# A change to a kernel

A Trainium2 kernel in Tile for eight cores. Each change is traced through the code before it is run; then its result is given, and at the end why.

## The reference

~~~python
import numpy as np
import jax
import jax.numpy as jnp
def _softmax(x, axis=-1):
    return jax.nn.softmax(x, axis=axis)
def _gelu(x):
    return jax.nn.gelu(x, approximate=True)
def _silu(x):
    return jax.nn.silu(x)
def _sigmoid(x):
    return jax.nn.sigmoid(x)
def _layernorm(x, axis=-1, eps=1e-05):
    m = jnp.mean(x, axis=axis, keepdims=True)
    v = jnp.var(x, axis=axis, keepdims=True)
    return (x - m) / jnp.sqrt(v + eps)
def _scatter_add(tgt, idx, src, axis=0):
    return tgt.at[idx].add(src)
def _segment_sum(src, seg, n):
    return jax.ops.segment_sum(src, seg, n)
kernel_name = 'mk_seq_postln_d1_jaxref_r8_f4a712'
def setup_float32(seed: int=0):
    np.random.seed(seed)
    _w = jnp.asarray
    def _L0_attn_setup():
        import jax, jax.numpy as jnp
        import numpy as np
        B, T, DM = (2, 256, 128)
        DH = 128
        NH = DM // DH
        ROTARY_BASE = 10000.0
        def fractional_rope(x, base):
            dh = x.shape[-1]
            rot, skip = jnp.split(x, 2, axis=-1)
            width = rot.shape[-1]
            half = width // 2
            t = rot.shape[-2]
            positions = jnp.arange(t)[:, None]
            dims = jnp.arange(half)
            ang_freqs = jnp.power(base, -dims / half)[None, :]
            radians = positions * ang_freqs
            cos = jnp.cos(radians).astype(x.dtype)
            sin = jnp.sin(radians).astype(x.dtype)
            even, odd = jnp.split(rot, 2, axis=-1)
            r_even = even * cos - odd * sin
            r_odd = even * sin + odd * cos
            return jnp.concatenate([r_even, r_odd, skip], axis=-1)
        key = jax.random.key(0)
        ks = jax.random.split(key, 5)
        scale = (1.0 / DM) ** 0.5
        x = jax.random.normal(ks[0], (B, T, DM), dtype=jnp.float32)
        wq = jax.random.normal(ks[1], (NH, DM, DH), dtype=jnp.float32) * scale
        wk = jax.random.normal(ks[2], (NH, DM, DH), dtype=jnp.float32) * scale
        wv = jax.random.normal(ks[3], (NH, DM, DH), dtype=jnp.float32) * scale
        wo = jax.random.normal(ks[4], (NH * DH, DM), dtype=jnp.float32) * (1.0 / (NH * DH)) ** 0.5
        return {'x': x, 'wq': wq, 'wk': wk, 'wv': wv, 'wo': wo}
    _L0_attn_in = _L0_attn_setup()
    def _L0_ffn_setup():
        import jax, jax.numpy as jnp
        import numpy as np
        def _binarize(w):
            alpha = jax.lax.stop_gradient(jnp.mean(jnp.abs(w), axis=1, keepdims=True))
            bw = alpha * jnp.sign(w)
            return w + jax.lax.stop_gradient(bw - w)
        key = jax.random.key(0)
        k1, k2, k3, k4, k5 = jax.random.split(key, 5)
        D, H = (128, 512)
        x = jax.random.normal(k1, (64, 196, D), dtype=jnp.float32)
        w1 = jax.random.normal(k2, (H, D), dtype=jnp.float32) * 0.02
        b1 = jax.random.normal(k3, (H,), dtype=jnp.float32) * 0.02
        w2 = jax.random.normal(k4, (D, H), dtype=jnp.float32) * 0.02
        b2 = jax.random.normal(k5, (D,), dtype=jnp.float32) * 0.02
        return {'x': x, 'w1': w1, 'b1': b1, 'w2': w2, 'b2': b2}
    _L0_ffn_in = _L0_ffn_setup()
    _d = {'L0_attn_x': _L0_attn_in['x'], 'L0_attn_wq': _L0_attn_in['wq'], 'L0_attn_wk': _L0_attn_in['wk'], 'L0_attn_wv': _L0_attn_in['wv'], 'L0_attn_wo': _L0_attn_in['wo'], 'L0_ffn_w1': _L0_ffn_in['w1'], 'L0_ffn_b1': _L0_ffn_in['b1'], 'L0_ffn_w2': _L0_ffn_in['w2'], 'L0_ffn_b2': _L0_ffn_in['b2']}
    _x0 = _d['L0_attn_x']
    _d['L0_attn_x'] = jax.random.normal(jax.random.fold_in(jax.random.key(0), 1), (8, 1024, 128), dtype=_x0.dtype)
    del _x0
    return _d
def reference_float32(L0_attn_x, L0_attn_wq, L0_attn_wk, L0_attn_wv, L0_attn_wo, L0_ffn_w1, L0_ffn_b1, L0_ffn_w2, L0_ffn_b2):
    def _L0_attn_ref(x, wq, wk, wv, wo):
        import jax, jax.numpy as jnp
        import numpy as np
        B, T, DM = (2, 256, 128)
        DH = 128
        NH = DM // DH
        ROTARY_BASE = 10000.0
        def fractional_rope(x, base):
            dh = x.shape[-1]
            rot, skip = jnp.split(x, 2, axis=-1)
            width = rot.shape[-1]
            half = width // 2
            t = rot.shape[-2]
            positions = jnp.arange(t)[:, None]
            dims = jnp.arange(half)
            ang_freqs = jnp.power(base, -dims / half)[None, :]
            radians = positions * ang_freqs
            cos = jnp.cos(radians).astype(x.dtype)
            sin = jnp.sin(radians).astype(x.dtype)
            even, odd = jnp.split(rot, 2, axis=-1)
            r_even = even * cos - odd * sin
            r_odd = even * sin + odd * cos
            return jnp.concatenate([r_even, r_odd, skip], axis=-1)
        b, t, dm = x.shape
        q = jnp.einsum('btd,hdk->bhtk', x, wq)
        k = jnp.einsum('btd,hdk->bhtk', x, wk)
        v = jnp.einsum('btd,hdk->bhtk', x, wv)
        q = fractional_rope(q, ROTARY_BASE)
        k = fractional_rope(k, ROTARY_BASE)
        inv_sqrt_dh = DH ** (-0.5)
        q = q * inv_sqrt_dh
        k = k * inv_sqrt_dh
        s = jnp.einsum('bhik,bhjk->bhij', q, k)
        i = jnp.arange(t)[:, None]
        j = jnp.arange(t)[None, :]
        mask = jnp.less(i, j).astype(s.dtype)
        s = s - 1e+30 * mask
        p = jax.nn.softmax(s, axis=-1)
        o = jnp.einsum('bhij,bhjv->bihv', p, v)
        o = jnp.reshape(o, (b, t, NH * DH))
        return jnp.einsum('bto,od->btd', o, wo)
    def _L0_ffn_ref(x, w1, b1, w2, b2):
        import jax, jax.numpy as jnp
        import numpy as np
        def _binarize(w):
            alpha = jax.lax.stop_gradient(jnp.mean(jnp.abs(w), axis=1, keepdims=True))
            bw = alpha * jnp.sign(w)
            return w + jax.lax.stop_gradient(bw - w)
        bw1 = _binarize(w1)
        h = jnp.einsum('bsd,hd->bsh', x, bw1) + b1
        h = jax.nn.gelu(h, approximate=False)
        bw2 = _binarize(w2)
        out = jnp.einsum('bsh,dh->bsd', h, bw2) + b2
        return out
    x = L0_attn_x
    x = _layernorm(x + _L0_attn_ref(x, L0_attn_wq, L0_attn_wk, L0_attn_wv, L0_attn_wo), axis=-1)
    x = _layernorm(x + _L0_ffn_ref(x, L0_ffn_w1, L0_ffn_b1, L0_ffn_w2, L0_ffn_b2), axis=-1)
    return x
_drawn_inputs = setup_float32
def setup_float32(seed=0):
    import zlib
    import numpy as np
    out = dict(_drawn_inputs(seed))
    spreads = {}
    factors = {'L0_attn_wq': 6.157, 'L0_attn_wk': 6.087, 'L0_ffn_b1': 8.0, 'L0_ffn_b2': 2.786}
    for name, (base, spread) in spreads.items():
        noise = np.random.default_rng([zlib.crc32(name.encode()), seed]).standard_normal(out[name].shape)
        drawn = base * np.exp(spread * noise) if base else spread * noise
        out[name] = jnp.asarray(drawn.astype(out[name].dtype))
    for name, factor in factors.items():
        out[name] = (out[name] * factor).astype(out[name].dtype)
    return out
def setup_inputs():
    return {k: jnp.asarray(v).astype(jnp.bfloat16) for k, v in setup_float32(0).items()}
def reference(**inputs):
    out = reference_float32(**{k: v.astype(jnp.float32) for k, v in inputs.items()})
    return jax.tree.map(lambda v: v.astype(jnp.bfloat16), out)
~~~

## The kernel

This version passes the check below.

~~~python
import numpy as np
import concourse.bass as bass
import concourse.tile as tile
from concourse import mybir
from concourse.libnrt import (
    CoreAddress,
    get_dma_mask_from_physical,
    logical_to_physical_core_id,
)
F32 = mybir.dt.float32
BF = mybir.dt.bfloat16
ACTF = mybir.ActivationFunctionType
ALU = mybir.AluOpType
AX = mybir.AxisListType
T, D, H = 1024, 128, 512
NB = T // 128
CH = [(0, 256), (256, 256), (512, 256), (768, 256)]
SC = 1.0 / 128.0
RMAX = 1e25
def input_shard_spec():
    return {"L0_attn_x": (("core_a", "core_b", "hbm"), None, None)}
def _tables():
    import ml_dtypes
    bf = ml_dtypes.bfloat16
    freqs = np.power(10000.0, -np.arange(32) / 32.0)
    rad = np.arange(T)[None, :] * freqs[:, None]
    c, s = np.cos(rad), np.sin(rad)
    cos = np.concatenate([c, c, c, c], axis=0)
    sin = np.concatenate([-s, s, -s, s], axis=0)
    rope = np.stack([cos, sin], axis=1).astype(bf)
    return rope
def kernel(tc, ins, outs):
    nc = tc.nc
    E = mybir.EngineType
    rope_np = _tables()
    rope_d = nc.inline_tensor(rope_np, name="ropetab")
    with (
        tc.sbuf_pool(name="cst", bufs=1) as cst,
        tc.sbuf_pool(name="wrk", bufs=4) as wrk,
        tc.psum_pool(name="ps", bufs=1) as ps,
    ):
        recv = [cst.tile([128, 8, tn // 128, D], BF, name=f"recv{i}") for i, (_, tn) in enumerate(CH)]
        with tc.manual_schedule(engines={E.PE, E.DVE, E.Activation, E.Pool, E.SP}):
            k = _Kernel(tc, nc, ins, outs[0], cst, wrk, ps, recv, rope_d)
            k.load()
            with tc.collective(replica_groups=[list(range(8))], shared_outs=[r[:] for r in recv], sems=len(CH) + 1) as cc:
                k.cc = cc
                k.run()
class _Kernel:
    def __init__(self, tc, nc, ins, out, cst, wrk, ps, recv, rope_d):
        self.tc, self.nc, self.ins, self.out = tc, nc, ins, out
        self.cst, self.wrk, self.ps, self.recv = cst, wrk, ps, recv
        self.rope_d = rope_d
        self.z, self.mv, self.rs = {}, {}, {}
        self.pab, self.P = {}, {}
        self.bufs = {}
    def sb(self, name, shape, dt=BF):
        t = self.cst.tile(shape, dt, name=name)
        setattr(self, name, t)
        return t
    def obank(self, name):
        return self.ps.tile([128, 512], F32, tag="o", bufs=2, name=name)
    def buf(self, name, shape, dt):
        if name not in self.bufs:
            self.bufs[name] = self.cst.tile(shape, dt, name=name)
        return self.bufs[name]
    def mid(self, name, dt=F32):
        return self.ps.tile([128, 512], dt, tag="mid", bufs=6, name=name)
    def load(self):
        nc, ins, sb = self.nc, self.ins, self.sb
        ones = sb("ones", [128, 128])
        nc.vector.memset(ones[:], 1.0)
        warm = sb("warm", [128, 512])
        nc.vector.memset(warm[:], 0.0)
        nhalf = sb("nhalf", [128, 8], F32)
        nc.vector.memset(nhalf[:], -0.5)
        x, xf = sb("x", [128, NB, D]), sb("xf", [128, 4, D])
        xr = ins["L0_attn_x"].rearrange("o (n p) d -> p (o n) d", p=128)
        xfr = ins["L0_attn_x"].rearrange("o (c p n) d -> p (o c) n d", c=2, p=128)[:, 0]
        wqk = sb("wqk", [128, 4, 64])
        rope = sb("rope", [128, 2, T])
        wv, wo = sb("wv", [128, 128]), sb("wo", [128, 128])
        w1, w2 = sb("w1", [128, 4, 128]), sb("w2", [128, 512])
        b1, b2 = sb("b1", [128, 4]), sb("b2", [128, 1])
        nc.sync.dma_start(out=xf[:], in_=xfr)
        nc.scalar.dma_start(out=wqk[:, 0:4:3, :], in_=ins["L0_attn_wq"][0].rearrange("m (a e) -> m a e", a=2))
        nc.sync.dma_start(out=wqk[:, 1:3, :], in_=ins["L0_attn_wk"][0].rearrange("m (a e) -> m a e", a=2))
        nc.scalar.dma_start(out=rope[:, 0, 0:512], in_=self.rope_d[:, 0, 0:512])
        nc.sync.dma_start(out=rope[:, 1, 0:512], in_=self.rope_d[:, 1, 0:512])
        nc.sync.dma_start(out=x[:, 4:8, :], in_=xr[:, 4:8, :])
        nc.sync.dma_start(out=wv[:], in_=ins["L0_attn_wv"][0])
        nc.sync.dma_start(out=wo[:], in_=ins["L0_attn_wo"][:, :])
        nc.sync.dma_start(out=rope[:, :, 512:1024], in_=self.rope_d[:, :, 512:1024])
        nc.sync.dma_start(out=b1[:], in_=ins["L0_ffn_b1"].rearrange("(p c) -> p c", c=4))
        nc.sync.dma_start(out=b2[:], in_=ins["L0_ffn_b2"].rearrange("(d o) -> d o", o=1))
        nc.sync.dma_start(out=x[:, 0:4, :], in_=xr[:, 0:4, :])
        for n, sh in (("xT", [128, T]), ("QT", [128, T]), ("KT", [128, T]), ("V", [128, NB, 132]), ("x1T", [128, T]),
                      ("G", [128, 4, T]), ("wsw", [128, 2, 64]), ("wvT", [128, 128]), ("wvo", [128, 128]), ("cen", [128, 128]), ("cen2", [128, 128]),
                      ("s1", [128, 4, 128]), ("s2", [128, 512]), ("w1T", [128, 4, 128]), ("w2T", [128, 4, 128]),
                      ("ident", [128, 128]), ("mask", [128, 128]), ("maskT", [128, 128]), ("zero", [128, 128]), ("b2m", [128, 128]),
                      ("b2r", [128, 128]), ("junk", [128, 512])):
            sb(n, sh)
        self.C = self.cen[:]
        sb("a1", [128, 4], F32)
        sb("b1f", [128, 4], F32)
        sb("a2", [128, 1], F32)
        sb("b2f", [128, 1], F32)
        sb("rl", [128, 8], F32)
        sb("rlc", [128, 8], F32)
        sb("ok", [128, 8])
        sb("flag", [1, 1], mybir.dt.int32)
        sb("PT", [128, NB, T])
        self.y = [sb(f"y{i}", [128, tn // 128, D]) for i, (_, tn) in enumerate(CH)]
        g = nc.gpsimd
        g.affine_select(out=self.ident[:], in_=ones[:], pattern=[[-1, 128]], compare_op=ALU.is_equal, fill=0.0, base=0, channel_multiplier=1)
        g.dma_start(out=w1[:], in_=ins["L0_ffn_w1"].rearrange("(p c) d -> p c d", c=4))
        g.dma_start(out=w2[:], in_=ins["L0_ffn_w2"][:, :])
        g.memset(self.zero[:], 0.0)
        g.memset(self.b2r[:], 0.0)
        g.affine_select(out=self.mask[:], in_=self.zero[:], pattern=[[-1, 128]], compare_op=ALU.is_ge, fill=-1e30, base=0, channel_multiplier=1)
        g.affine_select(out=self.maskT[:], in_=self.zero[:], pattern=[[1, 128]], compare_op=ALU.is_ge, fill=-1e30, base=0, channel_multiplier=-1)
        g.tensor_scalar(out=self.C, in0=self.ident[:], scalar1=-1.0 / 128, scalar2=None, op0=ALU.add)
        g.memset(self.V[:, :, 128:129], 1.0)
        g.tensor_copy(self.wsw[:, :, 0:32], wqk[:, 0:2, 32:64])
        g.tensor_copy(self.wsw[:, :, 32:64], wqk[:, 0:2, 0:32])
    def copy(self, eng, dst, src):
        {"a": self.nc.scalar.copy, "v": self.nc.vector.tensor_copy, "g": self.nc.gpsimd.tensor_copy}[eng](dst, src)
    def xtrans(self, c):
        p = self.mid(f"xT_p{c}", BF)
        for k in range(4):
            self.nc.tensor.transpose(p[:, k * 128:(k + 1) * 128], self.xf[:, k, :] if c == 0 else self.x[:, c * 4 + k, :], self.ident[:])
        self.P["xT", c] = p
    def xtcopy(self, c):
        p = self.P["xT", c]
        if c == 0:
            src = p[:].rearrange("d (n p) -> d p n", n=4)
            dst = self.xT[:, 0:512].rearrange("d (p n) -> d p n", n=4)
            self.copy("a", dst[:, 0:72, :], src[:, 0:72, :])
            self.copy("v", dst[:, 72:128, :], src[:, 72:128, :])
        else:
            self.copy("v", self.xT[:, 512:1024], p[:])
    def projmm(self, c):
        nc = self.nc
        xs = self.xT[:, c * 512:(c + 1) * 512]
        a, b, pc = self.mid(f"pa{c}"), self.mid(f"pb{c}"), self.mid(f"pc{c}")
        mms = [(a, self.wqk[:, 0:2, :]), (b, self.wsw[:, :, :]), (pc, self.wqk[:, 2:4, :])]
        for p, w in mms if c == 0 else mms[2:] + mms[:2]:
            nc.tensor.matmul(p[:], lhsT=w, rhs=xs, start=True, stop=True)
        t = self.wrk.tile([128, 2, 512], BF, name="t12", bufs=2)
        self.pab[c] = (a, b, pc, t)
    def ropemul(self, c, u):
        cs = slice(c * 512, (c + 1) * 512)
        self.nc.vector.tensor_tensor(out=self.pab[c][3][:, u, :], in0=self.pab[c][u][:, 0:512], in1=self.rope[:, u, cs], op=ALU.mult)
    def ropeadd(self, c, eng, dst, p0):
        t = self.pab[c][3]
        eng.tensor_tensor(out=dst[0:64, c * 512:(c + 1) * 512], in0=t[p0:p0 + 64, 0, :], in1=t[p0:p0 + 64, 1, :], op=ALU.add)
    def skip(self, c, u, eng="a"):
        cs = slice(c * 512, (c + 1) * 512)
        dst = (self.KT, self.QT)[u]
        (self.nc.scalar.copy if eng == "a" else self.nc.vector.tensor_copy)(dst[64:128, cs], self.pab[c][2][u * 64:u * 64 + 64, :])
    def wv_trans(self):
        p = self.mid("wT_p", BF)
        self.nc.tensor.transpose(p[:, 0:128], self.wv[:], self.ident[:])
        self.nc.scalar.copy(self.wvT[:], p[:, 0:128])
    def wvo_mm(self):
        p = self.mid("wvo_p")
        self.nc.tensor.matmul(p[:, 0:128], lhsT=self.wvT[:], rhs=self.wo[:], start=True, stop=True)
        self.nc.scalar.copy(self.wvo[:], p[:, 0:128])
    def vproj(self, c):
        pv = self.mid(f"pv{c}")
        for k in range(4):
            b = c * 4 + k
            self.nc.tensor.matmul(pv[:, k * 128:(k + 1) * 128], lhsT=self.xT[:, b * 128:(b + 1) * 128], rhs=self.wvo[:], start=True, stop=True)
        self.P["v", c] = pv
    def vcopy(self, c, eng):
        self.copy(eng, self.V[:, c * 4:(c + 1) * 4, 0:128], self.P["v", c][:].rearrange("p (k d) -> p k d", k=4))
    def w_load_prep(self):
        nc, g = self.nc, self.nc.gpsimd
        nc.scalar.activation(self.s1[:], self.w1[:], ACTF.Sign)
        nc.scalar.activation(self.s2[:], self.w2[:], ACTF.Sign)
        nc.scalar.activation(self.junk[:], self.w2[:], ACTF.Abs, accum_out=self.a2[:])
        nc.vector.tensor_reduce(out=self.a1[:], in_=self.w1[:], axis=AX.X, op=ALU.add, apply_absolute_value=True)
        g.tensor_scalar(out=self.a1[:], in0=self.a1[:], scalar1=1.0 / 128, scalar2=None, op0=ALU.mult)
        g.tensor_tensor(out=self.s1[:], in0=self.s1[:], in1=self.a1[:].unsqueeze(2).to_broadcast([128, 4, 128]), op=ALU.mult)
        g.tensor_scalar(out=self.a2[:], in0=self.a2[:], scalar1=1.0 / 512, scalar2=None, op0=ALU.mult)
        g.tensor_scalar(out=self.cen2[:], in0=self.cen[:], scalar1=self.a2[:, 0:1], scalar2=None, op0=ALU.mult)
        g.tensor_copy(self.b1f[:], self.b1[:])
        g.tensor_copy(self.b2f[:], self.b2[:])
        g.tensor_tensor(out=self.b2m[:], in0=self.zero[:], in1=self.b2f[:].to_broadcast([128, 128]), op=ALU.add)
    def w1_trans(self):
        p = self.P["w1"] = self.mid("w1T_p", BF)
        for k in range(4):
            self.nc.tensor.transpose(p[:, k * 128:(k + 1) * 128], self.s1[:, k, :], self.ident[:])
    def w2_trans(self):
        p = self.P["w2"] = self.mid("w2T_p")
        s2v = self.s2[:].rearrange("d (p c) -> d c p", c=4)
        for k in range(4):
            self.nc.tensor.matmul(p[:, k * 128:(k + 1) * 128], lhsT=s2v[:, k, :], rhs=self.cen2[:], start=True, stop=True)
    def b2_cen(self):
        p = self.P["b2"] = self.mid("b2_p")
        self.nc.tensor.matmul(p[:, 0:128], lhsT=self.b2m[:], rhs=self.C, start=True, stop=True)
    def probs(self, c, j):
        nc = self.nc
        q0 = max(c * 512, j * 128)
        n = (c + 1) * 512 - q0
        st = self.mid(f"st{c}_{j}")
        diag = j >= c * 4
        nc.tensor.matmul(st[:, 0:n], lhsT=self.KT[:, j * 128:(j + 1) * 128], rhs=self.QT[:, q0:q0 + n], start=True, stop=not diag)
        if diag:
            nc.tensor.matmul(st[:, 0:128], lhsT=self.ident[:], rhs=self.maskT[:], start=False, stop=True)
        self.P["st", c, j] = (st, q0, n)
    def exps(self, c, j):
        st, q0, n = self.P["st", c, j]
        self.nc.scalar.activation(self.PT[:, j, q0:q0 + n], st[:, 0:n], ACTF.Exp, scale=SC)
    def values(self, pr, exact=False, us=(0, 1)):
        nc = self.nc
        if 0 in us:
            O = (self.mid(f"xO{pr}") if exact else self.obank(f"O{pr}"))[:, 0:264].rearrange("p (u d) -> p u d", u=2)
            self.P["O", pr] = O
        O = self.P["O", pr]
        for u in us:
            b = pr * 2 + u
            for j in range(b + 1):
                nc.tensor.matmul(O[:, u, 0:129], lhsT=self.PT[:, j, b * 128:(b + 1) * 128], rhs=self.V[:, j, 0:129], start=(j == 0), stop=(j == b))
    def resid(self, pr):
        self.recip(pr)
        self.merge(pr)
    def recip(self, pr):
        O = self.P["O", pr]
        self.nc.vector.reciprocal(self.rl[:, pr * 2:pr * 2 + 2], O[:, :, 128:129].rearrange("p u o -> p (u o)"))
    def merge(self, pr):
        nc = self.nc
        O = self.P["O", pr]
        z = self.z[pr] = self.buf(f"z{pr}", [128, 2, 128], BF)
        for u in range(2):
            b = pr * 2 + u
            nc.vector.scalar_tensor_tensor(out=z[:, u, :], in0=O[:, u, 0:128], scalar=self.rl[:, b:b + 1], in1=self.x[:, b, :], op0=ALU.mult, op1=ALU.add)
    def stat1(self, pr):
        self.bn1(pr)
        self.var1(pr)
    def bn1(self, pr):
        nc = self.nc
        st6 = self.buf(f"st6{pr}", [128, 2, 6], F32)
        self.P["st6", pr] = st6
        mv = self.mv[pr] = self.buf(f"mv{pr}", [128, 2, 2], F32)
        for u in range(2):
            nc.vector.bn_stats(st6[:, u, :], self.z[pr][:, u, :])
    def var1(self, pr):
        nc = self.nc
        st6, mv = self.P["st6", pr], self.mv[pr]
        for u in range(2):
            nc.vector.bn_aggr(mv[:, u, :], st6[:, u, :])
        rs = self.rs[pr] = self.buf(f"rs{pr}", [128, 2], F32)
        nc.gpsimd.tensor_scalar(out=rs[:], in0=mv[:, :, 1], scalar1=1e-5, scalar2=None, op0=ALU.add)
        nc.gpsimd.tensor_tensor(out=rs[:], in0=rs[:], in1=self.nhalf[:, 0:2], op=ALU.pow)
    def norm1(self, pr, eng=None, us=(0, 1)):
        eng = eng or self.nc.vector
        x1 = self.P["x1", pr] = self.buf(f"x1{pr}", [128, 2, 128], BF)
        for u in us:
            eng.tensor_scalar(out=x1[:, u, :], in0=self.z[pr][:, u, :], scalar1=self.mv[pr][:, u, 0:1], scalar2=self.rs[pr][:, u:u + 1], op0=ALU.subtract, op1=ALU.mult)
    def xpose1(self, pr):
        p = self.P["xp", pr] = self.mid(f"xp{pr}", BF)
        for u in range(2):
            self.nc.tensor.transpose(p[:, u * 128:(u + 1) * 128], self.P["x1", pr][:, u, :], self.ident[:])
    def x1copy(self, pr, eng):
        self.copy(eng, self.x1T[:, pr * 256:(pr + 1) * 256], self.P["xp", pr][:, 0:256])
    def guard_clamp(self):
        self.nc.gpsimd.tensor_scalar(out=self.rlc[:], in0=self.rl[:], scalar1=1.0 / RMAX, scalar2=RMAX, op0=ALU.max, op1=ALU.min)
    def guard_ok(self):
        self.nc.vector.tensor_tensor(out=self.ok[:], in0=self.rlc[:], in1=self.rl[:], op=ALU.is_equal)
    def guard_count(self):
        p = self.P["cnt"] = self.mid("cnt_p")
        for b in range(NB):
            self.nc.tensor.matmul(p[:, 0:1], lhsT=self.ones[:], rhs=self.ok[:, b:b + 1], start=(b == 0), stop=(b == NB - 1))
    def guard_flag(self):
        self.nc.vector.tensor_scalar(out=self.flag[:], in0=self.P["cnt"][0:1, 0:1], scalar1=float(T), scalar2=None, op0=ALU.not_equal)
    def guard_load(self):
        self.redo = self.nc.values_load(self.flag[0:1, 0:1])
    def finish(self):
        with self.tc.If(self.redo != 0, preferred_fallthrough_block=False) as cmp:
            self.exact()
        with cmp.Else():
            self.tail()
    def exact(self):
        for pr in range(4):
            self.exact_probs(pr * 2)
            self.exact_probs(pr * 2 + 1)
            self.values(pr, exact=True)
            self.resid(pr)
            self.stat1(pr)
            self.norm1(pr)
            self.xpose1(pr)
            self.x1copy(pr, "v")
        for ci in range(4):
            self.ffn1(ci)
            self.gelu(ci)
            self.ffn2(ci, again=True)
            self.stat2(ci)
            self.norm2(ci)
            self.send(ci)
    def tail(self):
        self.cc.rebase()
        self.send(0)
        self.pow2(1)
        self.stat2(2)
        self.norm2(1)
        self.send(1)
        self.stat2(3)
        self.norm2(2)
        self.send(2)
        self.norm2(3)
        self.send(3)
    def exact_probs(self, b):
        nc = self.nc
        qs = slice(b * 128, (b + 1) * 128)
        groups = [(j0, min(j0 + 4, b + 1)) for j0 in range(0, b + 1, 4)]
        nm = self.buf(f"nm{b % 2}", [128, 2], F32)
        for gi, (j0, j1) in enumerate(groups):
            n = (j1 - j0) * 128
            S = self.mid(f"S{b}_{gi}")
            last = j1 == b + 1
            nc.tensor.matmul(S[:, 0:n], lhsT=self.QT[:, qs], rhs=self.KT[:, j0 * 128:j1 * 128], start=True, stop=not last)
            if last:
                nc.tensor.matmul(S[:, n - 128:n], lhsT=self.ident[:], rhs=self.mask[:], start=False, stop=True)
            nc.vector.tensor_reduce(out=nm[:, gi:gi + 1], in_=S[:, 0:n], axis=AX.X, op=ALU.max, negate=True)
        if len(groups) == 2:
            nc.vector.tensor_tensor(out=nm[:, 0:1], in0=nm[:, 0:1], in1=nm[:, 1:2], op=ALU.min)
        dg = self.buf(f"dg{b % 2}", [128, 128], BF)
        nc.vector.tensor_scalar(out=dg[:], in0=self.ident[:], scalar1=nm[:, 0:1], scalar2=None, op0=ALU.mult)
        for j0, j1 in groups:
            n = j1 - j0
            st = self.mid(f"xst{b}_{j0}")
            for j in range(j0, j1):
                js = slice((j - j0) * 128, (j - j0 + 1) * 128)
                nc.tensor.matmul(st[:, js], lhsT=self.KT[:, j * 128:(j + 1) * 128], rhs=self.QT[:, qs], start=(j == j0), stop=False)
                if j == b:
                    nc.tensor.matmul(st[:, js], lhsT=self.ident[:], rhs=self.maskT[:], start=False, stop=False)
            nc.tensor.matmul(st[:, 0:n * 128], lhsT=self.ones[:], rhs=dg[:].unsqueeze(1).to_broadcast([128, n, 128]), start=False, stop=True)
            nc.scalar.activation(self.PT[:, j0:j1, qs], st[:, 0:n * 128].rearrange("p (j q) -> p j q", q=128), ACTF.Exp, scale=SC)
    def ffn1(self, ci):
        t0, tn = CH[ci]
        for half in range(2):
            hp = self.P["h", ci, half] = self.mid(f"h{ci}_{half}")
            for q in range(2):
                self.nc.tensor.matmul(hp[:, q * tn:(q + 1) * tn], lhsT=self.w1T[:, half * 2 + q, :], rhs=self.x1T[:, t0:t0 + tn], start=True, stop=True)
    def gelu(self, ci):
        t0, tn = CH[ci]
        for cp in range(4):
            hp = self.P["h", ci, cp // 2]
            q = cp % 2
            self.nc.scalar.activation(self.G[:, cp, t0:t0 + tn], hp[:, q * tn:(q + 1) * tn], ACTF.Gelu, bias=self.b1f[:, cp:cp + 1])
    def ffn2(self, ci, again=False, ns=None):
        nc = self.nc
        t0, tn = CH[ci]
        nb = tn // 128
        xv = self.x1T[:, t0:t0 + tn].rearrange("d (p n) -> d n p", n=nb)
        if ci < 2 and not again and ns != (1,):
            self.P["fb", ci] = self.obank(f"f{ci}")
        f = self.P["f", ci] = self.P["fb", ci]
        for n in ns or range(nb):
            fs = f[:, n * 128:(n + 1) * 128]
            nc.tensor.matmul(fs, lhsT=xv[:, n, :], rhs=self.C, start=True, stop=False)
            nc.tensor.matmul(fs, lhsT=self.ones[:], rhs=self.b2r[:], start=False, stop=False)
            for cp in range(4):
                gv = self.G[:, cp, t0:t0 + tn].rearrange("h (p n) -> h n p", n=nb)
                nc.tensor.matmul(fs, lhsT=gv[:, n, :], rhs=self.w2T[:, cp, :], start=False, stop=(cp == 3))
    def stat2(self, ci):
        self.bn2(ci)
        self.pow2(ci)
    def bn2(self, ci):
        nc = self.nc
        t0, tn = CH[ci]
        nb = tn // 128
        f = self.P["f", ci]
        st6 = self.buf(f"st6b{ci}", [128, 4, 6], F32)
        mvs = self.buf(f"mvs{ci}", [128, 4, 2], F32)
        for n in range(nb):
            nc.vector.bn_stats(st6[:, n, :], f[:, n * 128:(n + 1) * 128])
        for n in range(nb):
            nc.vector.bn_aggr(mvs[:, n, :], st6[:, n, :])
        self.P["mvs", ci] = mvs
    def pow2(self, ci):
        nc = self.nc
        nb = CH[ci][1] // 128
        mvs = self.P["mvs", ci]
        rs4 = self.P["r", ci] = self.buf(f"rs4{ci}", [128, 4], F32)
        nc.gpsimd.tensor_scalar(out=rs4[:, 0:nb], in0=mvs[:, 0:nb, 1], scalar1=1e-5, scalar2=None, op0=ALU.add)
        nc.gpsimd.tensor_tensor(out=rs4[:, 0:nb], in0=rs4[:, 0:nb], in1=self.nhalf[:, 0:nb], op=ALU.pow)
    def norm2(self, ci):
        t0, tn = CH[ci]
        nb = tn // 128
        self.nc.vector.tensor_tensor(out=self.y[ci][:], in0=self.P["f", ci][:, 0:tn].rearrange("p (n d) -> p n d", n=nb), in1=self.P["r", ci][:, 0:nb].unsqueeze(2).to_broadcast([128, nb, 128]), op=ALU.mult)
    def send(self, ci):
        t0, tn = CH[ci]
        _send(self.tc, self.nc, self.cc, self.cc.sems[ci], self.cc.sems[len(CH)], self.recv[ci], self.y[ci], self.out, t0, tn)
    def keep_warm(self, n):
        p = self.mid("idle_p")
        for i in range(n):
            self.nc.tensor.matmul(p[:], lhsT=self.warm[:, 0:128], rhs=self.warm[:], start=True, stop=True)
    def run(self):
        nc = self.nc
        wp = self.mid("warm_p")
        for i in range(4):
            nc.tensor.matmul(wp[:], lhsT=self.warm[:, 0:128], rhs=self.warm[:], start=True, stop=True)
        v, g = nc.vector, nc.gpsimd
        self.xtrans(0)
        nc.tensor.matmul(wp[:], lhsT=self.warm[:, 0:128], rhs=self.warm[:], start=True, stop=True)
        self.xtcopy(0)
        self.w_load_prep()
        self.projmm(0)
        self.ropemul(0, 0)
        self.ropemul(0, 1)
        self.xtrans(1)
        self.skip(0, 0)
        self.wv_trans()
        self.xtcopy(1)
        self.skip(0, 1)
        self.ropeadd(0, v, self.QT, 0)
        self.ropeadd(0, v, self.KT, 64)
        self.wvo_mm()
        self.projmm(1)
        self.skip(1, 1)
        self.ropemul(1, 0)
        self.ropemul(1, 1)
        self.ropeadd(1, g, self.KT, 64)
        self.ropeadd(1, v, self.QT, 0)
        self.probs(0, 0)
        self.exps(0, 0)
        self.vproj(0)
        self.probs(0, 1)
        self.exps(0, 1)
        self.vcopy(0, "a")
        self.w1_trans()
        self.probs(0, 2)
        self.exps(0, 2)
        self.probs(0, 3)
        self.exps(0, 3)
        self.probs(1, 0)
        self.exps(1, 0)
        self.skip(1, 0, "v")
        self.copy("v", self.w1T[:], self.P["w1"][:].rearrange("p (k d) -> p k d", k=4))
        self.probs(1, 1)
        self.exps(1, 1)
        self.values(0)
        self.resid(0)
        self.probs(1, 2)
        self.exps(1, 2)
        self.stat1(0)
        self.probs(1, 3)
        self.exps(1, 3)
        self.values(1)
        self.resid(1)
        self.probs(1, 4)
        self.exps(1, 4)
        self.stat1(1)
        self.vproj(1)
        self.vcopy(1, "a")
        for j in range(5, 8):
            self.probs(1, j)
            self.exps(1, j)
        self.w2_trans()
        self.copy("a", self.w2T[:], self.P["w2"][:].rearrange("p (k d) -> p k d", k=4))
        self.b2_cen()
        self.norm1(0)
        self.copy("v", self.b2r[0:1, :], self.P["b2"][0:1, 0:128])
        self.norm1(1, g, us=(0,))
        self.values(2)
        self.recip(2)
        self.xpose1(0)
        self.x1copy(0, "v")
        self.merge(2)
        self.norm1(1, v, us=(1,))
        self.values(3, us=(0,))
        self.ffn1(0)
        self.gelu(0)
        self.values(3, us=(1,))
        self.stat1(2)
        self.recip(3)
        self.xpose1(1)
        self.x1copy(1, "v")
        self.merge(3)
        self.guard_clamp()
        self.ffn1(1)
        self.gelu(1)
        self.bn1(3)
        self.norm1(2)
        self.var1(3)
        self.ffn2(0)
        self.guard_ok()
        self.xpose1(2)
        self.guard_count()
        self.x1copy(2, "v")
        self.ffn1(2)
        self.gelu(2)
        self.ffn2(1, ns=(0,))
        self.guard_flag()
        self.stat2(0)
        self.norm1(3)
        self.xpose1(3)
        self.ffn2(1, ns=(1,))
        self.guard_load()
        self.x1copy(3, "v")
        self.ffn1(3)
        self.gelu(3)
        for ci in (2, 3):
            self.P["fb", ci] = self.mid(f"f{ci}")
            self.ffn2(ci)
        self.norm2(0)
        self.bn2(1)
        self.finish()
def _send(tc, nc, cc, sem, sent, recv, y, out, t0, tn):
    nb = tn // 128
    for arm in tc.SwitchCoreId([mybir.EngineType.Pool, mybir.EngineType.SP], n=128):
        rank = arm.logical % 8
        base = arm.logical - rank
        node = arm.node_id_4
        def phys(r):
            return logical_to_physical_core_id(base + r, node)
        dst = CoreAddress.from_physical(phys(0))
        if rank != 0:
            mask = get_dma_mask_from_physical(phys(rank), phys(0))
            cc.remote_dma(
                recv[:, rank, :, :], y[:], remote_sem=sem, pid=dst.pnc, routing_id=dst.rid,
                dma_engine_mask=mask, local_sem=sent,
            )
            if t0 == CH[-1][0]:
                cc.wait_inc(sent, len(CH) * mask.bit_count(), block_collective=True)
        else:
            inc = sum(get_dma_mask_from_physical(phys(r), phys(0)).bit_count() for r in range(1, 8))
            o = out[:, t0:t0 + tn, :].rearrange("r (p n) d -> p r (n d)", n=nb)
            nc.sync.dma_start(out=o[:, 0, :], in_=y[:].rearrange("p n d -> p (n d)"))
            if t0 == 0:
                cc.wait_entry_barrier(synchronizes=[])
            cc.wait_inc(sem, inc, acquire=[recv[:]])
            nc.sync.dma_start(out=o[:, 1:8, :], in_=recv[:, 1:8, :, :].rearrange("p r n d -> p r (n d)"))
~~~

## The check

Each version is built for the chip and then run in the instruction-level simulator with its race detector on. The run must end, and the outputs must be finite and agree with the reference within bounds. A version can fail by a data race, a semaphore race, a deadlock, NaN or inf, wrong values, a read of memory that it has not written, or a refusal by the build. The simulator fills memory that was never written with NaN and refuses most reads of bytes that still belong to an earlier tile. Tile gives a tile its slot at its first write; tiles of one tag take their slots in the order in which the code first writes them, while other ready work may be reordered; a deadlock over slots is found when the kernel is built.

## Change 1, to the kernel above

~~~diff
--- before.py
+++ after.py
@@ -54,18 +54,23 @@
         self.z, self.mv, self.rs = {}, {}, {}
         self.pab, self.P = {}, {}
         self.bufs = {}
+        self.no = self.nm = 0
+        self.banks = [ps.tile([128, 512], F32, name=f"bank{i}")[:] for i in range(8)]
     def sb(self, name, shape, dt=BF):
         t = self.cst.tile(shape, dt, name=name)
         setattr(self, name, t)
         return t
     def obank(self, name):
-        return self.ps.tile([128, 512], F32, tag="o", bufs=2, name=name)
+        self.no += 1
+        return self.banks[6 + self.no % 2]
     def buf(self, name, shape, dt):
         if name not in self.bufs:
             self.bufs[name] = self.cst.tile(shape, dt, name=name)
         return self.bufs[name]
     def mid(self, name, dt=F32):
-        return self.ps.tile([128, 512], dt, tag="mid", bufs=6, name=name)
+        self.nm += 1
+        b = self.banks[self.nm % 6]
+        return b if dt == F32 else b.bitcast(dt)
     def load(self):
         nc, ins, sb = self.nc, self.ins, self.sb
         ones = sb("ones", [128, 128])
@@ -126,19 +131,23 @@
     def copy(self, eng, dst, src):
         {"a": self.nc.scalar.copy, "v": self.nc.vector.tensor_copy, "g": self.nc.gpsimd.tensor_copy}[eng](dst, src)
     def xtrans(self, c):
-        p = self.mid(f"xT_p{c}", BF)
+        if c == 0:
+            self.P["xT", 0] = [self.mid(f"xT_p0{h}", BF) for h in range(2)]
+            for k in range(4):
+                p = self.P["xT", 0][k // 2]
+                self.nc.tensor.transpose(p[:, k % 2 * 128:(k % 2 + 1) * 128], self.xf[:, k, :], self.ident[:])
+            return
+        p = self.P["xT", c] = self.mid(f"xT_p{c}", BF)
         for k in range(4):
-            self.nc.tensor.transpose(p[:, k * 128:(k + 1) * 128], self.xf[:, k, :] if c == 0 else self.x[:, c * 4 + k, :], self.ident[:])
-        self.P["xT", c] = p
+            self.nc.tensor.transpose(p[:, k * 128:(k + 1) * 128], self.x[:, c * 4 + k, :], self.ident[:])
     def xtcopy(self, c):
         p = self.P["xT", c]
         if c == 0:
-            src = p[:].rearrange("d (n p) -> d p n", n=4)
-            dst = self.xT[:, 0:512].rearrange("d (p n) -> d p n", n=4)
-            self.copy("a", dst[:, 0:72, :], src[:, 0:72, :])
-            self.copy("v", dst[:, 72:128, :], src[:, 72:128, :])
+            dst = self.xT[:, 0:512].rearrange("d (p n) -> d n p", n=4)
+            for h in range(2):
+                self.copy("va"[h], dst[:, h * 2:h * 2 + 2, :], p[h][:, 0:256].rearrange("d (n p) -> d n p", n=2))
         else:
-            self.copy("v", self.xT[:, 512:1024], p[:])
+            self.copy("v", self.xT[:, 512:1024], p[:, 0:512])
     def projmm(self, c):
         nc = self.nc
         xs = self.xT[:, c * 512:(c + 1) * 512]
@@ -438,7 +447,7 @@
         self.probs(1, 0)
         self.exps(1, 0)
         self.skip(1, 0, "v")
-        self.copy("v", self.w1T[:], self.P["w1"][:].rearrange("p (k d) -> p k d", k=4))
+        self.copy("v", self.w1T[:], self.P["w1"][:, 0:512].rearrange("p (k d) -> p k d", k=4))
         self.probs(1, 1)
         self.exps(1, 1)
         self.values(0)
@@ -459,7 +468,7 @@
             self.probs(1, j)
             self.exps(1, j)
         self.w2_trans()
-        self.copy("a", self.w2T[:], self.P["w2"][:].rearrange("p (k d) -> p k d", k=4))
+        self.copy("a", self.w2T[:], self.P["w2"][:, 0:512].rearrange("p (k d) -> p k d", k=4))
         self.b2_cen()
         self.norm1(0)
         self.copy("v", self.b2r[0:1, :], self.P["b2"][0:1, 0:128])
~~~

### Trace

1. Hunks in the diff's order.
 - `__init__`: adds counters `self.no` and `self.nm`, and `self.banks`, eight [128,512] F32 PSUM tiles held for the whole kernel.
 - `obank`: returns bank 6 + no%2; the tag "o" is gone.
 - `mid`: returns bank nm%6, bitcast for BF; the tag "mid" with six slots is gone.
 - `xtrans`: chunk 0 now takes two mids of two transposes each; chunk 1 still takes one.
 - `xtcopy`: one copy per half, DVE then ACT; chunk 1 reads `p[:, 0:512]`.
 - `w1T` copy: reads columns 0:512.
 - `w2T` copy: reads columns 0:512 of an F32 bank.

2. Space and names. Eight tiles of 128 x 512 x 4 bytes are 2 KiB per partition each, which is exactly the eight PSUM banks the Trainium skill (PSUM) gives. They carry distinct names, as the `cst` tiles in a `bufs=1` pool do. No `sb(...)` name is "no", "nm" or "banks", and `nm` in `exact_probs` is a local. Nothing overwrites the counters.

3. Bitcast shapes. A BF view of a bank is [128,1024]. Do the readers cut it? `wv_trans` takes 0:128, `x1copy` 0:256, `xtcopy` 0:256 or 0:512, and w1 0:512. Each matches what was transposed. The w2 bank is F32, so 0:512 is the whole of it.

4. `xtrans(0)`/`xtcopy(0)`. Transpose k goes to half k//2, columns (k%2)*128. The destination view `d (p n) -> d n p` at n = 2h, 2h+1 receives source n = 0, 1, which are k = 2h, 2h+1. Token p*4+k lands where it landed before, and the two halves cover all 512 columns.

5. Lifetimes are now the main question. Before, a new mid could take a slot only after the old tile's accessors had released it. Now bank nm%6 is reused on the sixth later call whoever still has to read it, and Tile orders accesses only by code order on that persistent tile. So every reader of mid n must stand in the code before the writer of mid n+6. Numbers start at 1 because `self.nm += 1` comes first; `load` calls no mid.

6. First trips in `run`: warm_p 1 (bank 1), xT_p00 2, xT_p01 3, pa0 4, pb0 5, pc0 6 (bank 0), xT_p1 7 (bank 1), wT_p 8 (bank 2), wvo_p 9 (bank 3), pa1 10 (bank 4), pb1 11 (bank 5), pc1 12 (bank 0). The second warm use precedes 7. `xtcopy(0)` precedes 8 and 9. `ropemul(0,·)` precedes 10 and 11. `skip(0,0)` and `skip(0,1)` precede 12. These lifetimes hold.

7. Middle trips: st0_0 13 (bank 1), pv0 14 (bank 2), st0_1 15 (bank 3), w1T_p 16 (bank 4), st0_2 17 (bank 5), st0_3 18 (bank 0). Mid 18 shares bank 0 with pc1 (12). Have all reads of pc1 been made? `skip(1, 1)` runs directly after `projmm(1)`. The other reader, `self.skip(1, 0, "v")`, stands after `self.probs(0, 3)`, `self.exps(0, 3)`, `self.probs(1, 0)` and `self.exps(1, 0)`. It reads `self.pab[c][2][0:64, :]` of bank 0 after mid 18 was written there.

8. What does it then read? `probs(0,3)` has q0 = 384 and n = 128, so `st[:, 0:n]` overwrites columns 0:128 of bank 0; columns 128:512 still hold pc1. `diag` is true, so `maskT` is accumulated: with pattern +1 and multiplier -1, entries with column f < partition p get -1e30. Rows 0:64, columns 0:128 go to `KT[64:128, 512:640]`, so KT rows 64+p at keys 512+f hold about -1e30 for f < p < 64.

9. Is this a race instead? The PE write, the ACT `exps` read and the DVE `skip` read all touch one tile, so Tile serializes them. `skip` gets the later data deterministically. It is not a read of unwritten bytes, nor of another tile's bytes, since bank 0 is one tile.

10. Consequence. `probs(1,4)` multiplies KT columns 512:640 by QT. For key 512+f the score is about -1e30 times the sum of QT skip rows p > f, whose signs vary by query. Many scores are positive, near 1e30 to 1e32: finite in fp32. `exps` then computes Exp(score/128), which overflows to inf in PT. The diagonal mask adds only -1e30 and does not cancel this. `values(2)` and `values(3)` sum inf times V of both signs, giving inf or NaN, and the 129th column gives an inf denominator.

11. Does the guard rescue it? `rl` would be 0 or NaN, so `ok` is not 1, the count differs from T, and `exact()` is selected. That path reuses the same corrupted KT. `dg` holds the negated row maximum in BF, whose rounding near 1e31 is far above 128, so score plus shift is hugely positive or hugely negative. Exp gives inf, or all zeros and a reciprocal of 0. Either way NaN or inf reaches z and the output.

12. Remaining lifetimes. w1T_p 16 is copied before 22 (st1_3). pv1 is 24, w2T_p 28, b2_p 29, read before 35. xp0 30; h0 31, 32; xp1 33; h1 34, 35; xp2 36; cnt 37, read by `guard_flag` before 43. h2 38, 39; xp3 40; h3 41, 42; f2 43 (bank 1), f3 44 (bank 2). No mid follows in `tail`. In `exact` each mid is read before the next six, and `ffn2(again)` writes fb just before its readers.

13. obank: O0 bank 7, O1 bank 6, O2 7, O3 6, f0 7, f1 6. `merge(2)` precedes `ffn2(0)`, and `merge(3)` precedes `ffn2(1)`. These stay sound.

14. Weighing. The single fault found is certain on every schedule: mid 18 overwrites pc1 before `skip(1,0,"v")`. Because the overwriting scores carry -1e30, it should show as inf in PT and NaN afterwards rather than as merely wrong finite numbers. Finite wrong values is the lesser alternative.

Verdict before the run: it produces NaN or inf (chance of passing: 3 in 100).

### Result

The version produced NaN or inf.

~~~text
concourse.bass_interp.WorkerFailure: Worker process crashed during simulation: 1 (exit code 1), 2 (exit code 1), 3 (exit code 1), 4 (exit code 1), 5 (exit code 1), 6 (exit code 1), 7 (exit code 1), 8 (exit code 1)
Worker 1 raised bass_rust.NonfiniteError: dt.float32@bank5_114_set:[[512, 128], [1, 512]]_acted has 24732 nonfinite elements, 37.738037109375%
(The other workers' errors are in this exception's `raised`, and on stderr.)
~~~

## Trying a fix

Step 7 holds. The message's `bank5` is mid 23, `st1_4`, whose keys are the overwritten KT columns 512:640; its 24732 nonfinite elements of 65536 likely are what Exp gives. The repair puts the last `pc1` read before `probs(0, 3)` in the code.

~~~diff
--- before.py
+++ after.py
@@ -443,9 +443,9 @@
         self.probs(0, 2)
         self.exps(0, 2)
+        self.skip(1, 0, "v")
         self.probs(0, 3)
         self.exps(0, 3)
         self.probs(1, 0)
         self.exps(1, 0)
-        self.skip(1, 0, "v")
         self.copy("v", self.w1T[:], self.P["w1"][:, 0:512].rearrange("p (k d) -> p k d", k=4))
         self.probs(1, 1)
~~~

With the skip copy before mid 18, KT rows 64:128 again receive pc1. No DVE instruction lies between the old and new places, so DVE order is unchanged; the PE only waits for that copy. No call of `mid` moves, so all other bank numbers stay, and every other reader stands before the sixth later mid, but for those of fb in `exact`, which `ffn2(again)` writes just before them. The eight banks remain. What is left is a fault that the early NaN stop hid, in the guard, the branch arms or the send; the recount shows none. Chance of passing: 94 in 100.

The patched version passed the check.

The run passes with the `pc1` copy ahead of the `st0_3` write and bears out the lost value as the fault; the patched version was not run on a chip. The patch cures it: KT gets `pc1` again. `probs(0, 3)` now waits for that copy, so the PE gives up running ahead of it there. Any place between `self.projmm(1)` and `self.probs(0, 3)` would do. The fixed banks stay.

## Why change 1 failed

The deciding rule is Tile's: conflicting accesses to one persistent tile are kept in code order, so a late reader gets the newer contents. Before the change, `tag="mid", bufs=6` protected these lines: `st0_3` got no slot that `pc1` still held until `skip` had read it.

Step 10 leaves out a second source of overflow. Columns 63:128 of the overwritten bank hold ordinary unscaled scores of `st0_3`, and the same copy puts them into the skip rows of the other 65 keys, whose products can overflow Exp too.

A chip would be harmed: the overwrite lies in the program's own order, so it would compute from the same spoilt KT (not run).

The trace in hindsight. The forecast was right. Step 7 decided it, and steps 8 and 9 hold. Step 10 is incomplete: it follows only the keys that hold -1e30, f up to 62. The failing run stopped before the guard, so step 11's account of it and of `exact()` stays untested. The lifetimes called sound in steps 12 and 13 agree with the pass of the patched version, in which no call of `mid` or `obank` changed its number; for the arm that the run did not take they rest on the recount.

To carry over. When tagged tiles that are released after their last reader are replaced by fixed banks taken in rotation, number every allocation and check that each reader stands in the code before the writer that reuses its bank, with special care for a delayed reader such as `skip(1, 0, "v")`.
